# A change to a kernel

A Trainium2 kernel in raw Bass. Each change is traced through the code before it is run; then its result is given, and at the end why.

## The inputs

From the reference program:

~~~python
kernel_name = 'mk_audio_tower_d1_tok_audfeat4096_r4_644864'
~~~

The reference program's inputs, by name, type and shape:

~~~text
x: float32 [16, 64, 2048]
L0_tok_conv_in_w: float32 [128, 64, 7]
L0_tok_dw_w: float32 [128, 1, 5]
L0_tok_dw_b: float32 [128]
L0_tok_pw_w: float32 [128, 128, 1]
L0_tok_gn1_w: float32 [128]
L0_tok_gn1_b: float32 [128]
L0_tok_gn2_w: float32 [128]
L0_tok_gn2_b: float32 [128]
L0_attn_w_qa: float32 [1024, 384]
L0_attn_g_qa: float32 [384]
L0_attn_w_qb: float32 [384, 6144]
L0_attn_w_kva: float32 [1024, 192]
L0_attn_g_kva: float32 [128]
L0_attn_w_kvb: float32 [128, 8192]
L0_attn_w_o: float32 [4096, 1024]
L0_ffn_W_base: float32 [1024, 1024]
L0_ffn_b_base: float32 [1024]
L0_ffn_W_router: float32 [8, 1024]
L0_ffn_A: float32 [8, 16, 1024]
L0_ffn_B: float32 [8, 1024, 16]
~~~

## The kernel

This version passes the check below. Parts that the changes do not touch are left out, as marked.

~~~python
from contextlib import ExitStack
import concourse.bass as bass
from concourse import mybir
F32 = mybir.dt.float32
F16 = mybir.dt.float16
I32 = mybir.dt.int32
ALU = mybir.AluOpType
ACT = mybir.ActivationFunctionType
AX = mybir.AxisListType
B, CI, T, CH = 16, 64, 2048, 128
TAPS, PAD, DW_TAPS, DW_PAD = 7, 3, 5, 2
XW = T + 2 * PAD
PAIRS = (TAPS + 1) // 2
D = T // 2
P = 128
KT = D // P
QR, KVR, RD, NH = 384, 128, 64, 32
QT = QR // P
QK = RD + 128
TOK = B * CH
CHUNK = 512
# ... lines 22 to 26 left out
RAW_Q, RAW_K, RAW_V, RAW_O, RAW_R = 0, QR, QR + P, QR + 2 * P, QR + 2 * P + D
RAW = RAW_R + QT * RD
NE, RANK = 8, 16
HA = NE * RANK + NE
GN_EPS, LN_EPS, RMS_EPS = 1e-5, 1e-5, 1e-6
# ... lines 32 to 34 left out
CW_S = 2.0**12
LN_S, AW_S = 2.0**8, 2.0**8
QC_S, KC_S = 2.0**6, 2.0**6
KR_S, QRO_S = 2.0**7, 2.0**7
WP_S, WR_S, M_S = 2.0**9, 2.0**8, 2.0**10
QP_S = QC_S * WP_S / 2.0**7
PR_S = 2.0**12
O_S = 2.0**8
# ... lines 43 to 48 stand in the diff
        body(i, i % 2, lambda lag, i=i: 0 <= i - lag < B)
RSQRT_LINKS = 5
def wait_apart(eng, passed, *waits):
    for sem, value in waits:
        eng.wait_ge(sem, value)
    eng.sem_inc(passed, 1)
class Chain:
    def __init__(self, eng, sem, batch, per, passed=None):
        self.eng, self.sem, self.base, self.per, self.n = eng, sem, batch * per, per, 0
        self.passed = passed
    def __call__(self, ins, apart=True):
        self.n += 1
        assert self.n <= self.per
        ins.then_inc(self.sem, 1)
        if self.n < self.per and apart:
            if self.passed:
                wait_apart(self.eng, self.passed, (self.sem, self.base + self.n))
            else:
                self.eng.wait_ge(self.sem, self.base + self.n)
def rsqrt_by_power(pool, link, y, v, power, t):
    link(pool.tensor_tensor(y, v, power, ALU.pow))
    link(pool.tensor_tensor(t, y, y, ALU.mult))
    link(pool.tensor_tensor(t, t, v, ALU.mult))
# ... lines 72 to 78 stand in the diff
            return ctx.enter_context(nc.sbuf_tensor(name, shape, dt))
        def pb(name):
            return ctx.enter_context(nc.psum_tensor(name, [P, CHUNK], F32))
        def sem(name):
            return ctx.enter_context(nc.semaphore(name))
        x_f = keep["wide0"]
        x_h = [keep["wide1"][:, :].bitcast(F16)[:, i * XW:(i + 1) * XW] for i in range(2)]
        x_l = [sb(f"x_l{i}", [P, XW], F16) for i in range(2)]
        y1 = [sb(f"y1_{i}", [P, T]) for i in range(2)]
# ... lines 88 to 108 stand in the diff
            ("wc", 0, PAIRS * CH), ("pw", PAIRS * CH, CH), ("wqk", PAIRS * CH + CH, KT * (QR + KVR + RD)))}
        w_loaded = {n: sem(f"{n}_loaded") for n in ("wc", "pw", "wqk", "consts", "params", "gains")}
# ... lines 111 to 130 stand in the diff
        wqk_h = keep["wqk_h"][:, :].rearrange("p (k n) -> p k n", k=KT)
# ... lines 132 to 169 stand in the diff
            def weights_high(n, at=slice(None)):
# ... lines 171 to 208 stand in the diff
                    act.activation(g1[:, DW_PAD:DW_PAD + T], y1[1 - p][:, :], ACT.Gelu, bias=c12[:, 1:2],
                                   scale=c12[:, 0:1]).then_inc(gelu1_done, 1)
                if ok(0):
                    copy_y1(i, p, 2)
                if ok(HID):
# ... lines 214 to 225 stand in the diff
                    need(act, rms_step, b * RMS_STEPS, B * RMS_STEPS)
                    need(act, ss_done, b * 2, 2 * B)
                    act.activation(junk[:, :], q_ps[:, 0:QR], ACT.Square, scale=UN * QR ** -0.5,
                                   accum_out=ss[:, 0:1]).then_inc(ss_done, 1)
# ... lines 230 to 262 stand in the diff
            pool.memset(g1[:, DW_PAD + T:], 0.0).then_inc(zeroed, 1)
# ... lines 264 to 327 stand in the diff
            dve.memset(x_f[:, PAD - 1 + T:], 0.0).then_inc(zeroed_x, 1)
            def low(out, src, scale, high, done):
                dve.scalar_tensor_tensor(out=out, in0=src, scalar=scale, in1=high, op0=ALU.mult,
                                         op1=ALU.subtract).then_inc(done, 1)
            def weights_low(n, scale, at=slice(None), part=0):
                dve.wait_ge(w_hi[n], part + 1)
                low(keep[f"{n}_l"][:, at], raw[n][:, at], scale, keep[f"{n}_h"][:, at], w_lo[n])
# ... lines 335 to 341 stand in the diff
                link(dve.bn_aggr(out, bn))
                link(dve.scalar_tensor_tensor(out=out[:, 1:2], in0=out[:, 0:1], scalar=out[:, 0:1],
                                              in1=out[:, 1:2], op0=ALU.mult, op1=ALU.add))
            def tap(b, k):
                if k == 0:
                    dve.wait_ge(gelu1_done, b + 1)
                    need(dve, pw_done, b * 2, 2 * B)
                    dve.tensor_scalar(dw[:, :], g1[:, 0:2 * D:2], params[:, 0:1], params[:, 5:6],
                                      ALU.mult, ALU.add).then_inc(dw_step, 1)
                else:
                    dve.wait_ge(dw_step, b * DW_TAPS + k)
# ... lines 353 to 418 stand in the diff
                    stats1(i, p, 1)
# ... lines 420 to 519 stand in the diff
                    need(pe, st1_ready, i * 2, 2 * B)
                    need(pe, st2_ready, (i - HID) * 2 + 2, 2 * B)
# ... lines 522 to 559 stand in the diff
    register = eng.alloc_register(None)
    eng.reg_mov(register, value)
    return eng.snap(register, min_val=0, max_val=most)
class Round:
    def __init__(self, eng, t, parity=None):
        self.eng, self.t, self.known, self.kept = eng, t, isinstance(t, int), {}
# ... lines 566 to 590 left out
def attention_phase(nc, keep, raw_loaded, heads_d):
    with ExitStack() as ctx:
        def sb(name, shape, dt=F32):
            return ctx.enter_context(nc.sbuf_tensor(name, shape, dt))
        def pb(name, dt=F32):
            return ctx.enter_context(nc.psum_tensor(name, [P, CHUNK], dt))
        def sem(name):
            return ctx.enter_context(nc.semaphore(name))
# ... lines 599 to 613 left out
        s_ps, av_ps, out_ps = pb("s_ps"), pb("av_ps"), [pb("out_ps0"), pb("out_ps1")]
        start_banks = [prod_ps, s_ps, *out_ps]
        (prod_done, prod_hi, prod_lo, wr_hi, wr_lo, qp_done, qp_hi, qp_lo, rope_done, rot_step,
         z_hi, z_lo, zt_turned, sp_passed, s_done, max_step, exp_done, norm_step, p_hi, p_lo, p_turned,
         av_done, o_hi, o_lo, out_done, out_added) = (sem(n) for n in (
             "prod_done prod_hi prod_lo wr_hi wr_lo qp_done qp_hi qp_lo rope_done rot_step "
             "z_hi z_lo zt_turned sp_passed s_done max_step exp_done norm_step p_hi p_lo p_turned "
# ... lines 621 to 628 stand in the diff
            def run(t, more, parity=None):
                def at(k):
                    if isinstance(t, int) and not 0 <= t + k < ROUNDS:
# ... lines 632 to 638 left out
        def _(sp):
            def turn_rope(s):
                waits = [(z_lo, s + 1)]
                if not isinstance(s, int) or s >= 1:
                    waits.append((s_done, s))
# ... lines 644 to 686 left out
            def load(h, p):
                act.dma_start(raws[p][:, 0:RAW], heads_d[bass.ds(h, 1), :, :].rearrange("a p n -> (a p) n")
                              ).then_inc(raw_loaded[p], 16)
# ... lines 690 to 729 left out
            def low(out, src, scale, high, done):
                dve.scalar_tensor_tensor(out=out, in0=src, scalar=scale, in1=high, op0=ALU.mult,
                                         op1=ALU.subtract).then_inc(done, 1)
# ... lines 733 to 823 left out
        def _(pe):
# ... lines 825 to 913 left out
            def body(before, now, after, more):
                operands = score_operands(now, 0)
                for j in range(QUAD):
# ... lines 917 to 930 left out
                    if j < QUAD - 1:
                        operands = score_operands(now, j + 1)
                    if more and j:
# ... lines 934 to 946 stand in the diff
def ffn_phase(nc, keep, wb_d, ha_d, lb_d, bias_d, out_d):
    with ExitStack() as ctx:
        def sb(name, shape, dt=F32):
            return ctx.enter_context(nc.sbuf_tensor(name, shape, dt))
        def pb(name):
            return ctx.enter_context(nc.psum_tensor(name, [P, CHUNK], F32))
        def sem(name):
            return ctx.enter_context(nc.semaphore(name))
# ... lines 955 to 959 left out
        bias = sb("bias", [P, D])
        hid = sb("hid2", [P, D])
        hid_h, hid_l = sb("hid_h", [P, D], F16), sb("hid_l", [P, D], F16)
        ht_h = [sb(f"fht_h{i}", [P, KT, P], F16) for i in range(2)]
        ht_l = [sb(f"fht_l{i}", [P, KT, P], F16) for i in range(2)]
        result = [sb(f"result{i}", [P, D]) for i in range(2)]
        bn, st, cf, v = sb("fbn", [P, 2, 6]), sb("fst", [P, 2]), sb("fcf", [P, 2]), sb("fv", [P, 3])
# ... lines 967 to 988 left out
        resid, ident = keep["resid"], keep["consts"][:, 0:P]
        UN = 1.0 / (LN_S * AW_S)
# ... lines 991 to 1011 left out
            def body(i, p, ok):
                if ok(-1):
                    turn(i, 1 - p)
                if ok(0):
                    store(i, p)
# ... lines 1017 to 1075 left out
            def low(out, src, scale, high, done):
                dve.scalar_tensor_tensor(out=out, in0=src, scalar=scale, in1=high, op0=ALU.mult,
                                         op1=ALU.subtract).then_inc(done, 1)
# ... lines 1079 to 1150 left out
        def _(pe):
            def body(i, p, ok):
# ... lines 1153 to 1181 left out
                if ok(0):
# ... lines 1183 to 1185 left out
                    for hf in range(2):
                        sl = slice(hf * CHUNK, (hf + 1) * CHUNK)
# ... lines 1188 to 1193 left out
def build(nc, x_d, wc_d, pw_d, wqk_d, rows_d, params_d, consts_d, heads_d, wb_d, ha_d, lb_d, bias_d, out_d):
    nc.disable_value_cache = True
    with ExitStack() as whole:
        def make(ctx, shapes):
            return {n: ctx.enter_context(nc.sbuf_tensor(n, list(s), dt)) for n, s, dt in shapes}
# ... lines 1199 to 1206 stand in the diff
                keep.update(make(first, [
                    ("params", (P, 10), F32), ("gains", (P, QR + KVR), F32),
                    ("wc_h", (P, PAIRS * CH), F16), ("wc_l", (P, PAIRS * CH), F16),
# ... lines 1210 to 1227 left out
    wc = taps.reshape(CH, CI, PAIRS, 2).transpose(3, 1, 2, 0).reshape(P, PAIRS * CH)
    wqk = np.concatenate([a["attn_w_qa"], a["attn_w_kva"]], axis=1)
    wqk = wqk.reshape(KT, P, QR + KVR + RD).transpose(1, 0, 2).reshape(P, -1)
    params = np.concatenate([a["tok_dw_w"][:, 0, :], np.stack([a[f"tok_{n}"] for n in (
        "dw_b", "gn1_w", "gn1_b", "gn2_w", "gn2_b")], axis=1)], axis=1)
# ... lines 1233 to 1256 left out
~~~

## The check

Each version is built for the chip and then run in the instruction-level simulator with its race detector on. The run must end, and the outputs must be finite and agree with the reference within bounds. A version can fail by a data race, a semaphore race, a deadlock, NaN or inf, wrong values, a read of memory that it has not written, or a refusal by the build. The simulator fills memory that was never written with NaN and refuses most reads of bytes that still belong to an earlier tile. The race detector takes semaphore waits and drains, with what follows from them, as order. Queue order serves between TensorE's matmuls and transposes, except in the row-tile case below; on another engine it does not order a compute instruction's write after an earlier compute instruction's read, whatever the distance. It also counts as data races, when nothing orders them, two engines on one PSUM bank and 32-partition quadrant, reads included; two matmuls from different row tiles of one tiling mode into one bank and quadrant; and two Pool instructions in which different Q7 cores both read or both write the same 16 partitions, the cores being counted from each operand's start partition. A wait on an engine's compute instruction covers its earlier compute instructions. Most reads of SBUF or PSUM bytes last written under another tensor's name are refused, padding included.

## Change 1, to the kernel above

~~~diff
--- before.py
+++ after.py
@@ -43,6 +43,7 @@
 HW_S, LB_S = 2.0**8, 2.0**8
 GN_SCALE = CW_S
 assert QP_S * KC_S == KR_S * QRO_S
+assert QC_S == KC_S
 assert HW_S * LB_S == LN_S * AW_S
 def pipeline(eng, body, first, lags, steady, unroll=2):
     for i in range(first, B + max(lags)):
@@ -72,7 +73,7 @@
     link(pool.tensor_scalar(t, t, -0.5, 1.5, ALU.mult, ALU.add))
     link(pool.tensor_tensor(y, y, t, ALU.mult))
 def token_phase(nc, keep, raw_loaded, x_d, wc_d, wqk_d, pw_d, rows_d, params_d, consts_d, heads_d):
-    AHEAD, MID, HID, PROJ, TAIL = -2, 1, 2, 3, 4
+    AHEAD, MID, HID, PROJ, TAIL, LOW = -1, 1, 2, 3, 4, 5
     LAST = B - 1
     with ExitStack() as ctx:
         def sb(name, shape, dt=F32):
@@ -88,21 +89,23 @@
         g1 = sb("g1", [P, T + 2 * DW_PAD])
         dw = sb("dw", [P, D])
         hid = sb("hid", [P, D])
-        ht_h, ht_l = sb("ht_h", [P, D], F16), sb("ht_l", [P, D], F16)
-        q_g, k_g, k_n = sb("q_g", [P, QR]), sb("k_g", [P, KVR]), sb("k_n", [P, KVR])
-        diag = sb("diag", [P, P])
+        hid2 = sb("hid_hl", [P, 2 * D], F16)
+        ht = sb("ht", [P, 2 * KT, P], F16)
+        q_g, k_g = sb("q_g", [P, QR]), sb("k_g", [P, KVR])
         kr_a, kr_b, kr2 = sb("kr_a", [P, RD]), sb("kr_b", [P, RD]), sb("kr2", [P, 2 * RD])
+        lat2 = sb("lat2", [P, 2, QR + 2 * RD], F16)
         bn1, bn2, bn3 = sb("bn1", [P, 4, 6]), sb("bn2", [P, 2, 6]), sb("bn3", [P, 2, 6])
         st = sb("st", [P, 4])
         s = sb("s", [P, 4])
         half = sb("half", [P, 2])
-        msq, gv, gy, gt, c12 = (sb(n, [P, w]) for n, w in (("msq", 2), ("gv", 2), ("gy", 2), ("gt", 2), ("c12", 4)))
+        msq, gv, gy, yg, gt, c12 = (sb(n, [P, w]) for n, w in (
+            ("msq", 2), ("gv", 2), ("gy", 2), ("yg", 2), ("gt", 2), ("c12", 4)))
         st3 = sb("st3", [P, 2])
-        lv, ly, lt, lc = (sb(n, [P, 1]) for n in ("lv", "ly", "lt", "lc"))
+        lv, ly, lt, lc, lm = (sb(n, [P, 1]) for n in ("lv", "ly", "lt", "lc", "lm"))
         junk = sb("junk", [P, QR], F16)
         ss, rv, ry, rt, nrm, rinv = (sb(n, [P, 2]) for n in ("ss", "rv", "ry", "rt", "nrm", "rinv"))
-        conv_ps = [pb("conv_ps0"), pb("conv_ps1")]
-        stat_ps, turn_ps = pb("stat_ps"), pb("turn_ps")
+        conv_ps = [pb("conv_ps0"), pb("conv_ps1"), pb("conv_ps2")]
+        stat_ps = pb("stat_ps")
         pw_ps = [pb("pw_ps0"), pb("pw_ps1")]
         q_ps, kv_ps = pb("q_ps"), pb("kv_ps")
         raw = {n: keep["resid"][:, (B - 6) * D + at:(B - 6) * D + at + width] for n, at, width in (
@@ -111,20 +114,20 @@
         w_hi, w_lo = {n: sem(f"{n}_hi") for n in ("wc", "wqk")}, {n: sem(f"{n}_lo") for n in ("wc", "wqk")}
         quarter = KT * (QR + KVR + RD) // 4
         QUARTERS = [slice(k * quarter, (k + 1) * quarter) for k in range(4)]
-        (pool_passed, dve_passed, zeroed, zeroed_x, x_loaded, x_hi, x_lo, conv_done, y1_copied, bn1_done,
-         st1_ready, st2_ready, stat_done, s_copied, gn_step, gelu1_done, dw_step, pw_scaled, pw_done,
-         bn2_done, gelu2_done, bn3_step, ln_step, hid_done, ht_done, ht_hi, ht_lo, proj_done, ss_done,
-         rms_step, rinv_done, q_taken, diag_done, kn_done, kr_step, tail1_done, tail2_done, t1_hi, t1_lo,
-         kc_hi, kc_lo, t2_hi, t2_lo) = (sem(n) for n in (
-             "pool_passed dve_passed zeroed zeroed_x x_loaded x_hi x_lo conv_done y1_copied bn1_done "
-             "st1_ready st2_ready stat_done s_copied gn_step gelu1_done dw_step pw_scaled pw_done "
-             "bn2_done gelu2_done bn3_step ln_step hid_done ht_done ht_hi ht_lo proj_done ss_done "
-             "rms_step rinv_done q_taken diag_done kn_done kr_step tail1_done tail2_done t1_hi t1_lo "
-             "kc_hi kc_lo t2_hi t2_lo").split())
+        (pool_passed, dve_passed, sp_passed, zeroed, zeroed_x, head_loaded, head_hi, head_lo, x_loaded, x_hi,
+         x_lo, conv_done, y1_copied, bn1_done, st1_ready, st2_ready, stat_done, s_copied, gn_step, gelu1_done,
+         dw_step, pw_scaled, pw_done, bn2_done, gelu2_done, bn3_step, ln_step, hid_done, hid_hi, hid_lo,
+         hid_turned, proj_done, ss_done, rms_step, rinv_done, q_taken, kr_step, lat_hi, lat_lo, kc_hi, kc_lo,
+         lat_turned, kc_turned) = (sem(n) for n in (
+             "pool_passed dve_passed tsp_passed zeroed zeroed_x head_loaded head_hi head_lo x_loaded x_hi "
+             "x_lo conv_done y1_copied bn1_done st1_ready st2_ready stat_done s_copied gn_step gelu1_done "
+             "dw_step pw_scaled pw_done bn2_done gelu2_done bn3_step ln_step hid_done hid_hi hid_lo "
+             "hid_turned proj_done ss_done rms_step rinv_done q_taken kr_step lat_hi lat_lo kc_hi kc_lo "
+             "lat_turned kc_turned").split())
         ZEROED = 5
-        GN_STEPS, LN_STEPS, RMS_STEPS = 11, 8, 8
+        GN_STEPS, LN_STEPS, RMS_STEPS, KR_STEPS = 11, 8, 7, 5
         params, gains, resid = keep["params"], keep["gains"], keep["resid"]
-        ident = keep["consts"][:, 0:P]
+        lat, kc = keep["lat"], keep["kc"]
         cos, sin = keep["consts"][:, P:P + RD], keep["consts"][:, P + RD:P + 2 * RD]
         wc_h = keep["wc_h"][:, :].rearrange("p (m c) -> p m c", m=PAIRS)
         wc_l = keep["wc_l"][:, :].rearrange("p (m c) -> p m c", m=PAIRS)
@@ -132,38 +135,57 @@
         wqk_l = keep["wqk_l"][:, :].rearrange("p (k n) -> p k n", k=KT)
         GN1 = 6
         UN = 1.0 / (LN_S * AW_S)
-        lags = list(range(AHEAD, TAIL + 1))
+        HEAD = 2 * CHUNK + 8
+        lags = list(range(AHEAD, LOW + 1))
         block = ctx.enter_context(nc.Block())
         def need(eng, sem, value, most):
-            if isinstance(value, int):
-                value = min(value, most)
-                if value <= 0:
-                    return
-            eng.wait_ge(sem, value)
+            value = min(value, most)
+            if value > 0:
+                eng.wait_ge(sem, value)
         @block.sync
         def _(sp):
-            def load(b):
-                sp.dma_start(x_f[0:CI, PAD:PAD + T], x_d[bass.ds(b, 1), :, :].rearrange("a c t -> (a c) t")
-                             ).then_inc(x_loaded, 16)
-                sp.dma_start(x_f[CI:P, PAD - 1:PAD - 1 + T],
-                             x_d[bass.ds(b, 1), :, :].rearrange("a c t -> (a c) t")).then_inc(x_loaded, 16)
+            def load(b, lo, hi, done):
+                xs = x_d[b:b + 1, :, :].rearrange("a c t -> (a c) t")
+                for rows, pad in ((slice(0, CI), PAD), (slice(CI, P), PAD - 1)):
+                    at = slice(max(lo - pad, 0), min(hi - pad, T))
+                    sp.dma_start(x_f[rows, at.start + pad:at.stop + pad], xs[:, at]).then_inc(done, 16)
+            def body(i, p, ok):
+                if ok(PROJ):
+                    b = i - PROJ
+                    sp.wait_ge(hid_lo, b + 1)
+                    need(sp, proj_done, b, B)
+                    sp.dma_start_transpose(ht[:, :, :], hid2[:, :]).then_inc(hid_turned, 16)
+                if ok(LOW):
+                    b = i - LOW
+                    sp.wait_ge(lat_lo, b * 2 + 2)
+                    sp.dma_start_transpose(lat[:, 0:8, b * P:(b + 1) * P],
+                                           lat2[:, :, :].rearrange("p a n -> p (a n)")).then_inc(lat_turned, 16)
+                    sp.wait_ge(kc_lo, b + 1)
+                    sp.dma_start_transpose(lat[:, 8:10, b * P:(b + 1) * P],
+                                           kc[:, b * 2 * P:(b + 1) * 2 * P]).then_inc(kc_turned, 16)
+                if ok(-2) and i >= -1:
+                    sp.wait_ge(x_hi, i + 2)
+                    sp.wait_ge(x_lo, i + 2)
+                    load(i + 2, 0, XW, x_loaded)
+                if i == B - 2:
+                    sp.wait_ge(x_hi, B)
+                    sp.wait_ge(x_lo, B)
+                    sp.dma_start(keep["wide0"][:, 0:RAW], heads_d[0, :, :]).then_inc(raw_loaded[0], 16)
+                if i == B:
+                    sp.wait_ge(conv_done, 4 * B)
+                    sp.dma_start(keep["wide1"][:, 0:RAW], heads_d[1, :, :]).then_inc(raw_loaded[1], 16)
+            sp.wait_ge(zeroed_x, 2)
+            load(0, 0, HEAD, head_loaded)
             sp.dma_start(raw["wc"], wc_d).then_inc(w_loaded["wc"], 16)
-            sp.wait_ge(zeroed_x, 2)
-            load(0)
+            load(0, HEAD, XW, x_loaded)
             sp.dma_start(keep["params"][:, :], params_d).then_inc(w_loaded["params"], 16)
             sp.dma_start(raw["pw"], pw_d).then_inc(w_loaded["pw"], 16)
             sp.dma_start(raw["wqk"], wqk_d).then_inc(w_loaded["wqk"], 16)
             sp.dma_start(keep["consts"][:, :], consts_d).then_inc(w_loaded["consts"], 16)
             sp.dma_start(keep["gains"][:, :], rows_d.partition_broadcast(P)).then_inc(w_loaded["gains"], 16)
-            with sp.Fori(1, B) as b:
-                sp.wait_ge(x_hi, b)
-                sp.wait_ge(x_lo, b)
-                load(b)
-            sp.wait_ge(x_hi, B)
-            sp.wait_ge(x_lo, B)
-            sp.dma_start(keep["wide0"][:, 0:RAW], heads_d[0, :, :]).then_inc(raw_loaded[0], 16)
-            sp.wait_ge(conv_done, 4 * B)
-            sp.dma_start(keep["wide1"][:, 0:RAW], heads_d[1, :, :]).then_inc(raw_loaded[1], 16)
+            pipeline(sp, body, -1, lags, LOW)
+            sp.wait_ge(lat_turned, B * 16)
+            sp.wait_ge(kc_turned, B * 16)
         @block.scalar
         def _(act):
             scales = {"wc": CW_S, "wqk": AW_S}
@@ -171,38 +193,44 @@
                 act.wait_ge(w_loaded[n], 16)
                 act.activation(keep[f"{n}_h"][:, at], raw[n][:, at], ACT.Copy, scale=scales[n]
                                ).then_inc(w_hi[n], 1)
-            def x_high(b, p):
+            def x_high(b):
+                p = b % 2
+                at = slice(None)
+                if b == 0:
+                    act.wait_ge(head_loaded, 32)
+                    act.activation(x_h[0][:, 0:HEAD], x_f[:, 0:HEAD], ACT.Copy).then_inc(head_hi, 1)
+                    weights_high("wc")
+                    at = slice(HEAD, XW)
                 act.wait_ge(x_loaded, b * 32 + 32)
                 need(act, conv_done, b * 4 - 4, 4 * B)
-                act.activation(x_h[p][:, :], x_f[:, :], ACT.Copy).then_inc(x_hi, 1)
+                act.activation(x_h[p][:, at], x_f[:, at], ACT.Copy).then_inc(x_hi, 1)
             def copy_y1(i, p, c):
                 act.wait_ge(conv_done, i * 4 + (c + 1))
                 if c == 0:
                     need(act, gelu1_done, i - 1, B)
-                act.activation(y1[p][:, c * CHUNK:(c + 1) * CHUNK], conv_ps[c % 2][:, :], ACT.Copy
+                act.activation(y1[p][:, c * CHUNK:(c + 1) * CHUNK], conv_ps[(i * 4 + c) % 3][:, :], ACT.Copy
                                ).then_inc(y1_copied, 1)
-                if isinstance(i, int) and i == 1:
+                if i == 1:
                     weights_high("wqk", QUARTERS[c])
-            def hidden_high(b, hf):
-                act.wait_ge(ht_done, b * 2 + (hf + 1))
-                if hf == 0:
-                    need(act, proj_done, b, B)
-                act.activation(ht_h[:, hf * CHUNK:(hf + 1) * CHUNK], turn_ps[:, :], ACT.Copy,
-                               scale=LN_S).then_inc(ht_hi, 1)
             def body(i, p, ok):
-                if isinstance(i, int) and i == 0:
+                if ok(PROJ):
+                    b = i - PROJ
+                    act.wait_ge(ln_step, b * LN_STEPS + LN_STEPS)
+                    need(act, hid_lo, b, B)
+                    act.activation(hid[:, :], resid[:, b * D:(b + 1) * D], ACT.Identity, bias=lc[:, 0:1],
+                                   scale=ly[:, 0:1]).then_inc(hid_done, 1)
+                    act.wait_ge(hid_done, b + 1)
+                    need(act, hid_turned, b * 16, B * 16)
+                    act.activation(hid2[:, 0:D], hid[:, :], ACT.Copy, scale=LN_S).then_inc(hid_hi, 1)
+                if i == 0:
                     act.wait_ge(w_loaded["pw"], 16)
                     act.activation(keep["pw"][:, :], raw["pw"], ACT.Copy, scale=GN_SCALE).then_inc(pw_scaled, 1)
                 if ok(0):
                     copy_y1(i, p, 0)
-                if isinstance(i, int) and i == 0:
-                    x_high(1, 1)
-                if ok(PROJ):
-                    hidden_high(i - PROJ, 0)
+                if ok(AHEAD):
+                    x_high(i - AHEAD)
                 if ok(0):
                     copy_y1(i, p, 1)
-                if ok(PROJ):
-                    hidden_high(i - PROJ, 1)
                 if ok(MID):
                     act.wait_ge(gn_step, i * GN_STEPS)
                     need(act, dw_step, (i - MID) * DW_TAPS, B * DW_TAPS)
@@ -214,12 +242,19 @@
                     b = i - HID
                     act.wait_ge(gn_step, i * GN_STEPS)
                     for hf in range(2):
-                        act.activation(resid[:, bass.ds(b * D + hf * CHUNK, CHUNK)], pw_ps[hf][:, :],
+                        act.activation(resid[:, b * D + hf * CHUNK:b * D + (hf + 1) * CHUNK], pw_ps[hf][:, :],
                                        ACT.Gelu, bias=c12[:, 3:4], scale=c12[:, 2:3]).then_inc(gelu2_done, 1)
                 if ok(0):
                     copy_y1(i, p, 3)
-                if ok(AHEAD) and (not isinstance(i, int) or i != -1):
-                    x_high(i - AHEAD, p)
+                if ok(TAIL):
+                    b = i - TAIL
+                    act.wait_ge(rinv_done, b + 1)
+                    act.wait_ge(kr_step, b * KR_STEPS + KR_STEPS)
+                    need(act, lat_turned, b * 16, B * 16)
+                    act.activation(lat2[:, 0, 0:QR], q_g[:, :], ACT.Copy, scale=rinv[:, 0:1]).then_inc(lat_hi, 1)
+                    act.activation(lat2[:, 0, QR:], kr2[:, :], ACT.Copy, scale=QC_S).then_inc(lat_hi, 1)
+                    act.activation(kc[:, b * 2 * P:b * 2 * P + P], k_g[:, :], ACT.Copy, scale=rinv[:, 1:2]
+                                   ).then_inc(kc_hi, 1)
                 if ok(PROJ):
                     b = i - PROJ
                     act.wait_ge(proj_done, b + 1)
@@ -230,33 +265,8 @@
                     act.wait_ge(ss_done, b * 2 + 1)
                     act.activation(junk[:, 0:KVR], kv_ps[:, 0:KVR], ACT.Square, scale=UN * KVR ** -0.5,
                                    accum_out=ss[:, 1:2]).then_inc(ss_done, 1)
-                if ok(TAIL):
-                    b = i - TAIL
-                    act.wait_ge(kn_done, b + 1)
-                    act.activation(keep["kc_h"][:, bass.ds(b * P, P)], k_n[:, :], ACT.Copy, scale=KC_S
-                                   ).then_inc(kc_hi, 1)
-                if ok(TAIL):
-                    b = i - TAIL
-                    act.wait_ge(tail1_done, b + 1)
-                    act.activation(keep["qct_h"][:, :, bass.ds(b * P, P)],
-                                   turn_ps[:, 0:QR].rearrange("p (k n) -> p k n", k=QT),
-                                   ACT.Copy, scale=QC_S).then_inc(t1_hi, 1)
-                    act.activation(keep["kct_h"][:, bass.ds(b * P, P)], turn_ps[:, QR:QR + P],
-                                   ACT.Copy, scale=KC_S).then_inc(t1_hi, 1)
-                if ok(HID):
-                    b = i - HID
-                    act.wait_ge(ln_step, b * LN_STEPS + LN_STEPS)
-                    need(act, ht_done, b * 2, 2 * B)
-                    act.activation(hid[:, :], resid[:, bass.ds(b * D, D)], ACT.Identity, bias=lc[:, 0:1],
-                                   scale=ly[:, 0:1]).then_inc(hid_done, 1)
-                if ok(TAIL):
-                    b = i - TAIL
-                    act.wait_ge(tail2_done, b + 1)
-                    act.activation(keep["kr_h"][:, bass.ds(b * P, P)], turn_ps[:, 0:P], ACT.Copy,
-                                   scale=KR_S * UN).then_inc(t2_hi, 1)
-            weights_high("wc")
             act.wait_ge(zeroed, ZEROED)
-            pipeline(act, body, AHEAD, lags, TAIL)
+            pipeline(act, body, -1, lags, LOW)
         @block.gpsimd
         def _(pool):
             pool.memset(g1[:, 0:DW_PAD], 0.0).then_inc(zeroed, 1)
@@ -264,64 +274,74 @@
             pool.memset(st[:, :], 1.0).then_inc(zeroed, 1)
             pool.memset(half[:, :], -0.5).then_inc(zeroed, 1)
             pool.memset(keep["mean_mat"][:, :], 1.0 / P).then_inc(zeroed, 1)
-            def x_low(b, p):
+            def x_low(b):
                 wait_apart(pool, pool_passed, (x_hi, b + 1))
+                p = b % 2
                 pool.tensor_tensor(x_l[p][:, :], x_f[:, :], x_h[p][:, :], ALU.subtract).then_inc(x_lo, 1)
             def group_norms(i):
                 waits = [(s_copied, i)]
-                if not isinstance(i, int) or i >= 2:
-                    waits.append((gelu1_done, i - MID if not isinstance(i, int) else min(i - MID, B)))
-                if not isinstance(i, int) or i >= 3:
+                if i >= 2:
+                    waits.append((gelu1_done, min(i - MID, B)))
+                if i >= 3:
                     waits.append((gelu2_done, i * 2 - 2 * HID))
                 wait_apart(pool, pool_passed, *waits)
                 link = Chain(pool, gn_step, i - 1, GN_STEPS, pool_passed)
                 mean, sq = s[:, 0:4:2], s[:, 1:4:2]
+                scale, bias = c12[:, 0:4:2], c12[:, 1:4:2]
                 link(pool.tensor_tensor(msq[:, :], mean, mean, ALU.mult))
                 link(pool.tensor_tensor(msq[:, :], sq, msq[:, :], ALU.subtract))
                 link(pool.tensor_scalar(gv[:, :], msq[:, :], 0.0, GN_EPS * GN_SCALE ** 2, ALU.max, ALU.add))
-                rsqrt_by_power(pool, link, gy[:, :], gv[:, :], half[:, :], gt[:, :])
-                scale, bias = c12[:, 0:4:2], c12[:, 1:4:2]
-                link(pool.tensor_tensor(scale, gy[:, :], params[:, GN1:GN1 + 4:2], ALU.mult))
+                link(pool.tensor_tensor(gy[:, :], gv[:, :], half[:, :], ALU.pow))
+                link(pool.tensor_tensor(yg[:, :], gy[:, :], params[:, GN1:GN1 + 4:2], ALU.mult), apart=False)
+                link(pool.tensor_tensor(gt[:, :], gy[:, :], gy[:, :], ALU.mult))
+                link(pool.tensor_tensor(gt[:, :], gt[:, :], gv[:, :], ALU.mult))
+                link(pool.tensor_scalar(gt[:, :], gt[:, :], -0.5, 1.5, ALU.mult, ALU.add))
+                link(pool.tensor_tensor(scale, yg[:, :], gt[:, :], ALU.mult))
                 link(pool.tensor_tensor(msq[:, :], mean, scale, ALU.mult))
                 link(pool.tensor_tensor(bias, params[:, GN1 + 1:GN1 + 4:2], msq[:, :], ALU.subtract))
                 assert link.n == GN_STEPS
             def latent_scales(b):
                 waits = [(ss_done, b * 2 + 2)]
-                if not isinstance(b, int) or b >= 1:
+                if b >= 1:
                     waits.append((rinv_done, b))
                 wait_apart(pool, pool_passed, *waits)
                 link = Chain(pool, rms_step, b, RMS_STEPS, pool_passed)
                 link(pool.tensor_scalar(rv[:, :], ss[:, :], 1e-30, None, ALU.max))
-                rsqrt_by_power(pool, link, ry[:, :], rv[:, :], half[:, :], rt[:, :])
-                link(pool.tensor_tensor(nrm[:, :], rv[:, :], ry[:, :], ALU.mult))
-                link(pool.tensor_scalar(nrm[:, :], nrm[:, :], LN_S * AW_S, RMS_EPS * LN_S * AW_S,
+                link(pool.tensor_tensor(ry[:, :], rv[:, :], half[:, :], ALU.pow))
+                link(pool.tensor_tensor(rv[:, :], rv[:, :], ry[:, :], ALU.mult))
+                link(pool.tensor_tensor(rt[:, :], rv[:, :], ry[:, :], ALU.mult))
+                link(pool.tensor_scalar(rt[:, :], rt[:, :], -0.5, 1.5, ALU.mult, ALU.add))
+                link(pool.tensor_tensor(nrm[:, :], rv[:, :], rt[:, :], ALU.mult))
+                link(pool.tensor_scalar(nrm[:, :], nrm[:, :], LN_S * AW_S / QC_S, RMS_EPS * LN_S * AW_S / QC_S,
                                         ALU.mult, ALU.add))
                 assert link.n == RMS_STEPS
             def layer_norm(b):
                 waits = [(bn3_step, b * 3 + 3)]
-                if not isinstance(b, int) or b >= 1:
+                if b >= 1:
                     waits.append((hid_done, b))
                 wait_apart(pool, pool_passed, *waits)
                 link = Chain(pool, ln_step, b, LN_STEPS, pool_passed)
                 link(pool.tensor_scalar(lv[:, :], st3[:, 1:2], LN_EPS, None, ALU.add))
-                rsqrt_by_power(pool, link, ly[:, :], lv[:, :], half[:, 0:1], lt[:, :])
-                link(pool.tensor_tensor(lc[:, :], st3[:, 0:1], ly[:, :], ALU.mult))
-                link(pool.tensor_scalar(lc[:, :], lc[:, :], -1.0, None, ALU.mult))
+                link(pool.tensor_tensor(ly[:, :], lv[:, :], half[:, 0:1], ALU.pow))
+                link(pool.tensor_scalar(lm[:, :], st3[:, 0:1], -1.0, None, ALU.mult), apart=False)
+                link(pool.tensor_tensor(lt[:, :], ly[:, :], ly[:, :], ALU.mult))
+                link(pool.tensor_tensor(lt[:, :], lt[:, :], lv[:, :], ALU.mult))
+                link(pool.tensor_scalar(lt[:, :], lt[:, :], -0.5, 1.5, ALU.mult, ALU.add))
+                link(pool.tensor_tensor(ly[:, :], ly[:, :], lt[:, :], ALU.mult))
+                link(pool.tensor_tensor(lc[:, :], lm[:, :], ly[:, :], ALU.mult))
                 assert link.n == LN_STEPS
             def body(i, p, ok):
-                if isinstance(i, int) and i == 0:
-                    x_low(1, 1)
                 if ok(MID) or ok(HID):
                     group_norms(i)
+                if ok(AHEAD) and i >= 0:
+                    x_low(i - AHEAD)
                 if ok(TAIL):
                     latent_scales(i - TAIL)
                 if ok(HID):
                     layer_norm(i - HID)
-                if ok(AHEAD) and (not isinstance(i, int) or i >= 0):
-                    x_low(i - AHEAD, p)
             pool.wait_ge(zeroed, ZEROED)
             pool.wait_ge(w_loaded["params"], 16)
-            pipeline(pool, body, AHEAD, lags, TAIL)
+            pipeline(pool, body, -1, lags, LOW)
         @block.vector
         def _(dve):
             dve.memset(x_f[:, 0:PAD], 0.0).then_inc(zeroed_x, 1)
@@ -335,7 +355,7 @@
             def stats1(i, p, c):
                 dve.wait_ge(y1_copied, i * 4 + (c + 1))
                 dve.bn_stats(bn1[:, c, :], y1[p][:, c * CHUNK:(c + 1) * CHUNK]).then_inc(bn1_done, 1)
-                if isinstance(i, int) and i == 1:
+                if i == 1:
                     weights_low("wqk", AW_S, QUARTERS[c], c)
             def mean_and_square(ready, b, out, bn):
                 link = Chain(dve, ready, b, 2)
@@ -353,66 +373,59 @@
                     dve.scalar_tensor_tensor(out=dw[:, :], in0=g1[:, k:k + 2 * D - 1:2],
                                              scalar=params[:, k:k + 1], in1=dw[:, :],
                                              op0=ALU.mult, op1=ALU.add).then_inc(dw_step, 1)
-            def hidden_low(b, hf):
-                dve.wait_ge(ht_hi, b * 2 + (hf + 1))
-                sl = slice(hf * CHUNK, (hf + 1) * CHUNK)
-                low(ht_l[:, sl], turn_ps[:, :], LN_S, ht_h[:, sl], ht_lo)
             def take_latents(b):
                 dve.wait_ge(ss_done, b * 2 + 2)
-                need(dve, tail1_done, b, B)
-                need(dve, kn_done, b, B)
+                HR = RD // 2
+                KR = UN * KR_S / QC_S
+                for out, src, table in ((kr_a[:, :], kv_ps[:, KVR:KVR + RD], cos),
+                                        (kr_b[:, 0:HR], kv_ps[:, KVR + HR:KVR + RD], sin[:, 0:HR]),
+                                        (kr_b[:, HR:RD], kv_ps[:, KVR:KVR + HR], sin[:, HR:RD])):
+                    dve.scalar_tensor_tensor(out=out, in0=src, scalar=KR, in1=table, op0=ALU.mult,
+                                             op1=ALU.mult).then_inc(kr_step, 1)
+                need(dve, lat_lo, b * 2, 2 * B)
+                need(dve, kc_lo, b, B)
                 dve.tensor_tensor(q_g[:, :], q_ps[:, 0:QR], gains[:, 0:QR], ALU.mult).then_inc(q_taken, 1)
                 dve.tensor_tensor(k_g[:, :], kv_ps[:, 0:KVR], gains[:, QR:QR + KVR], ALU.mult
                                   ).then_inc(q_taken, 1)
-                HR = RD // 2
-                need(dve, kr_step, b * 5, 5 * B)
-                dve.tensor_tensor(kr_a[:, :], kv_ps[:, KVR:KVR + RD], cos, ALU.mult).then_inc(kr_step, 1)
-                dve.tensor_tensor(kr_b[:, 0:HR], kv_ps[:, KVR + HR:KVR + RD], sin[:, 0:HR], ALU.mult
-                                  ).then_inc(kr_step, 1)
-                dve.tensor_tensor(kr_b[:, HR:RD], kv_ps[:, KVR:KVR + HR], sin[:, HR:RD], ALU.mult
-                                  ).then_inc(kr_step, 1)
             def add_rotary(b):
-                dve.wait_ge(kr_step, b * 5 + 3)
-                need(dve, tail2_done, b, B)
-                for half in range(2):
-                    dve.tensor_tensor(kr2[:, half * RD:(half + 1) * RD], kr_a[:, :], kr_b[:, :], ALU.add
+                dve.wait_ge(kr_step, b * KR_STEPS + 3)
+                for hf in range(2):
+                    dve.tensor_tensor(kr2[:, hf * RD:(hf + 1) * RD], kr_a[:, :], kr_b[:, :], ALU.add
                                       ).then_inc(kr_step, 1)
-            def latent_norms(b):
-                dve.wait_ge(rms_step, b * RMS_STEPS + RMS_STEPS)
-                need(dve, kn_done, b, B)
-                dve.reciprocal(rinv[:, :], nrm[:, :]).then_inc(rinv_done, 1)
-                dve.wait_ge(rinv_done, b + 1)
-                dve.wait_ge(q_taken, b * 2 + 2)
-                need(dve, tail1_done, b, B)
-                need(dve, kc_lo, b, B)
-                dve.tensor_scalar(diag[:, :], ident, rinv[:, 0:1], None, ALU.mult).then_inc(diag_done, 1)
-                dve.tensor_scalar(k_n[:, :], k_g[:, :], rinv[:, 1:2], None, ALU.mult).then_inc(kn_done, 1)
+            def latents_low(b):
+                dve.wait_ge(lat_hi, b * 2 + 2)
+                dve.wait_ge(kc_hi, b + 1)
+                low(lat2[:, 1, 0:QR], q_g[:, :], rinv[:, 0:1], lat2[:, 0, 0:QR], lat_lo)
+                low(lat2[:, 1, QR:], kr2[:, :], QC_S, lat2[:, 0, QR:], lat_lo)
+                at = b * 2 * P
+                low(kc[:, at + P:at + 2 * P], k_g[:, :], rinv[:, 1:2], kc[:, at:at + P], kc_lo)
             def body(i, p, ok):
-                if isinstance(i, int) and i == -1:
+                if i == -1:
+                    dve.wait_ge(head_hi, 1)
+                    dve.tensor_tensor(x_l[0][:, 0:HEAD], x_f[:, 0:HEAD], x_h[0][:, 0:HEAD], ALU.subtract
+                                      ).then_inc(head_lo, 1)
+                    weights_low("wc", CW_S)
                     dve.wait_ge(x_hi, 1)
-                    dve.tensor_tensor(x_l[0][:, :], x_f[:, :], x_h[0][:, :], ALU.subtract).then_inc(x_lo, 1)
-                if isinstance(i, int) and i == 2:
+                    dve.tensor_tensor(x_l[0][:, HEAD:], x_f[:, HEAD:], x_h[0][:, HEAD:], ALU.subtract
+                                      ).then_inc(x_lo, 1)
+                if i == 2:
                     for n in ("consts", "gains"):
                         dve.wait_ge(w_loaded[n], 16)
-                if ok(HID):
-                    b = i - HID
-                    for hf in range(2):
-                        dve.wait_ge(pw_done, b * 2 + (hf + 1))
-                        dve.bn_stats(bn2[:, hf, :], pw_ps[hf][:, :]).then_inc(bn2_done, 1)
-                    wait_apart(dve, dve_passed, (bn2_done, b * 2 + 2), (stat_done, i - 1))
-                    mean_and_square(st2_ready, b, st[:, 2:4], bn2[:, :, :])
                 if ok(MID) or ok(HID):
                     dve.wait_ge(stat_done, i)
                     need(dve, gn_step, (i - 1) * GN_STEPS, (LAST + HID) * GN_STEPS)
                     dve.tensor_copy(s[:, :], stat_ps[:, 0:4]).then_inc(s_copied, 1)
+                if ok(PROJ):
+                    b = i - PROJ
+                    dve.wait_ge(hid_hi, b + 1)
+                    need(dve, hid_turned, b * 16, B * 16)
+                    low(hid2[:, D:2 * D], hid[:, :], LN_S, hid2[:, 0:D], hid_lo)
+                if ok(LOW):
+                    latents_low(i - LOW)
                 if ok(TAIL):
                     take_latents(i - TAIL)
-                if ok(PROJ):
-                    hidden_low(i - PROJ, 0)
                 if ok(0):
                     stats1(i, p, 0)
-                if ok(PROJ):
-                    hidden_low(i - PROJ, 1)
                 if ok(TAIL):
                     add_rotary(i - TAIL)
                 if ok(0):
@@ -420,100 +433,84 @@
                 if ok(MID):
                     for k in range(DW_TAPS):
                         tap(i - MID, k)
-                if ok(0):
-                    stats1(i, p, 2)
-                if ok(TAIL):
-                    latent_norms(i - TAIL)
                 if ok(HID):
                     b = i - HID
                     dve.wait_ge(gelu2_done, b * 2 + 2)
                     for hf in range(2):
-                        dve.bn_stats(bn3[:, hf, :], resid[:, bass.ds(b * D + hf * CHUNK, CHUNK)]
+                        dve.bn_stats(bn3[:, hf, :], resid[:, b * D + hf * CHUNK:b * D + (hf + 1) * CHUNK]
                                      ).then_inc(bn3_step, 1)
                     waits = [(bn3_step, b * 3 + 2)]
-                    if not isinstance(b, int) or b >= 1:
+                    if b >= 1:
                         waits.append((ln_step, b * LN_STEPS))
                     wait_apart(dve, dve_passed, *waits)
                     dve.bn_aggr(st3[:, :], bn3[:, :, :]).then_inc(bn3_step, 1)
-                if ok(0):
+                if ok(TAIL):
+                    b = i - TAIL
+                    dve.wait_ge(rms_step, b * RMS_STEPS + RMS_STEPS)
+                    dve.reciprocal(rinv[:, :], nrm[:, :]).then_inc(rinv_done, 1)
+                if ok(0):
+                    stats1(i, p, 2)
                     stats1(i, p, 3)
                     waits = [(bn1_done, i * 4 + 4)]
-                    if not isinstance(i, int) or i >= 1:
+                    if i >= 1:
                         waits.append((stat_done, i))
                     wait_apart(dve, dve_passed, *waits)
                     mean_and_square(st1_ready, i, st[:, 0:2], bn1[:, :, :])
-                if ok(TAIL):
-                    b = i - TAIL
-                    dve.wait_ge(t1_hi, b * 2 + 2)
-                    low(keep["qct_l"][:, :, bass.ds(b * P, P)],
-                        turn_ps[:, 0:QR].rearrange("p (k n) -> p k n", k=QT), QC_S,
-                        keep["qct_h"][:, :, bass.ds(b * P, P)], t1_lo)
-                    low(keep["kct_l"][:, bass.ds(b * P, P)], turn_ps[:, QR:QR + P], KC_S,
-                        keep["kct_h"][:, bass.ds(b * P, P)], t1_lo)
-                    dve.wait_ge(kc_hi, b + 1)
-                    low(keep["kc_l"][:, bass.ds(b * P, P)], k_n[:, :], KC_S,
-                        keep["kc_h"][:, bass.ds(b * P, P)], kc_lo)
-                if ok(TAIL):
-                    b = i - TAIL
-                    dve.wait_ge(t2_hi, b + 1)
-                    low(keep["kr_l"][:, bass.ds(b * P, P)], turn_ps[:, 0:P], KR_S * UN,
-                        keep["kr_h"][:, bass.ds(b * P, P)], t2_lo)
-            weights_low("wc", CW_S)
+                if ok(MID):
+                    b = i - MID
+                    for hf in range(2):
+                        dve.wait_ge(pw_done, b * 2 + (hf + 1))
+                        dve.bn_stats(bn2[:, hf, :], pw_ps[hf][:, :]).then_inc(bn2_done, 1)
+                    wait_apart(dve, dve_passed, (bn2_done, b * 2 + 2), (stat_done, i))
+                    mean_and_square(st2_ready, b, st[:, 2:4], bn2[:, :, :])
             dve.wait_ge(zeroed, ZEROED)
             dve.wait_ge(w_loaded["params"], 16)
-            pipeline(dve, body, -1, lags, TAIL)
+            pipeline(dve, body, -1, lags, LOW)
         @block.tensor
         def _(pe):
             def conv(i, p, c):
-                if c == 0:
+                if i == 0 and c < 2:
+                    pe.wait_ge(head_hi, 1)
+                else:
                     pe.wait_ge(x_hi, i + 1)
-                need(pe, y1_copied, i * 4 + (c - 1), 4 * B)
+                need(pe, y1_copied, i * 4 + (c - 2), 4 * B)
                 n = 0
                 for w, x in ((wc_h, x_h), (wc_l, x_h), (wc_h, x_l)):
-                    if x is x_l and c == 0:
-                        pe.wait_ge(x_lo, i + 1)
+                    if x is x_l:
+                        if i == 0 and c < 2:
+                            pe.wait_ge(head_lo, 1)
+                        else:
+                            pe.wait_ge(x_lo, i + 1)
                     for m in range(PAIRS):
                         lo = c * CHUNK + 2 * m
-                        last = pe.matmul(conv_ps[c % 2][:, :], w[:, m, :], x[p][:, lo:lo + CHUNK],
+                        last = pe.matmul(conv_ps[(i * 4 + c) % 3][:, :], w[:, m, :], x[p][:, lo:lo + CHUNK],
                                          start=n == 0, stop=n == 3 * PAIRS - 1)
                         n += 1
                 last.then_inc(conv_done, 1)
-            def turn_hidden(b, hf):
-                if hf == 0:
-                    pe.wait_ge(hid_done, b + 1)
-                    need(pe, t2_lo, b - 1, B)
-                need(pe, ht_lo, b * 2 + hf, 2 * B)
-                for k in range(4):
-                    last = pe.transpose(turn_ps[:, k * P:(k + 1) * P],
-                                        hid[:, (4 * hf + k) * P:(4 * hf + k + 1) * P], ident)
-                last.then_inc(ht_done, 1)
             def pointwise(b):
                 pe.wait_ge(dw_step, b * DW_TAPS + DW_TAPS)
                 need(pe, gelu2_done, b * 2, 2 * B)
                 for hf in range(2):
                     pe.matmul(pw_ps[hf][:, :], keep["pw"][:, :], dw[:, hf * CHUNK:(hf + 1) * CHUNK],
                               start=True, stop=True).then_inc(pw_done, 1)
-            def project(b, hf):
-                if hf == 0:
-                    need(pe, q_taken, b * 2, 2 * B)
-                    need(pe, kr_step, b * 5 - 2, 5 * B)
-                pe.wait_ge(ht_lo, b * 2 + (hf + 1))
-                for k in range(hf * (KT // 2), (hf + 1) * (KT // 2)):
-                    for n, (h, w) in enumerate(((ht_h, wqk_h), (ht_h, wqk_l), (ht_l, wqk_h))):
-                        lhs = h[:, k * P:(k + 1) * P]
+            def project(b):
+                need(pe, q_taken, b * 2, 2 * B)
+                need(pe, kr_step, b * KR_STEPS - 2, KR_STEPS * B)
+                pe.wait_ge(hid_turned, b * 16 + 16)
+                for k in range(KT):
+                    for n, (h, w) in enumerate(((0, wqk_h), (0, wqk_l), (KT, wqk_h))):
+                        lhs = ht[:, h + k, :]
                         first, end = k == 0 and n == 0, k == KT - 1 and n == 2
                         pe.matmul(q_ps[:, 0:QR], lhs, w[:, k, 0:QR], start=first, stop=end)
                         last = pe.matmul(kv_ps[:, 0:KVR + RD], lhs, w[:, k, QR:QR + KVR + RD],
                                          start=first, stop=end)
-                if hf:
-                    last.then_inc(proj_done, 1)
+                last.then_inc(proj_done, 1)
             def body(i, p, ok):
-                if isinstance(i, int) and i == 1:
+                if i == 1:
                     pe.wait_ge(zeroed, ZEROED)
                     pe.wait_ge(pw_scaled, 1)
-                if isinstance(i, int) and i == 3:
+                if i == 3:
                     pe.wait_ge(w_lo["wqk"], 4)
-                    pe.wait_ge(w_loaded["consts"], 16)
                 if ok(0):
                     conv(i, p, 0)
                 if ok(MID) or ok(HID):
@@ -522,38 +519,16 @@
                     need(pe, s_copied, i - 1, LAST + HID)
                     pe.matmul(stat_ps[:, 0:4], keep["mean_mat"][:, :], st[:, :], start=True, stop=True
                               ).then_inc(stat_done, 1)
-                if ok(PROJ):
-                    turn_hidden(i - PROJ, 0)
                 if ok(0):
                     conv(i, p, 1)
-                if ok(PROJ):
-                    turn_hidden(i - PROJ, 1)
-                if ok(0):
                     conv(i, p, 2)
-                if ok(PROJ):
-                    project(i - PROJ, 0)
-                if ok(0):
                     conv(i, p, 3)
                 if ok(PROJ):
-                    project(i - PROJ, 1)
-                if ok(TAIL):
-                    b = i - TAIL
-                    pe.wait_ge(diag_done, b + 1)
-                    pe.wait_ge(kn_done, b + 1)
-                    need(pe, ht_lo, b * 2 + 4, 2 * B)
-                    for k in range(QT):
-                        pe.matmul(turn_ps[:, k * P:(k + 1) * P], q_g[:, k * P:(k + 1) * P], diag[:, :],
-                                  start=True, stop=True)
-                    pe.transpose(turn_ps[:, QR:QR + P], k_n[:, :], ident).then_inc(tail1_done, 1)
+                    project(i - PROJ)
                 if ok(MID):
                     pointwise(i - MID)
-                if ok(TAIL):
-                    b = i - TAIL
-                    pe.wait_ge(kr_step, b * 5 + 5)
-                    pe.wait_ge(t1_lo, b * 2 + 2)
-                    pe.transpose(turn_ps[:, 0:P], kr2[:, :], ident).then_inc(tail2_done, 1)
             pe.wait_ge(w_lo["wc"], 1)
-            pipeline(pe, body, 0, lags, TAIL)
+            pipeline(pe, body, 0, lags, LOW)
 def fresh(eng, value, most):
     if isinstance(value, int):
         return value
@@ -621,8 +596,9 @@
              "av_done o_hi o_lo out_done out_added").split())
         resid = keep["resid"]
         cos, sin = keep["consts"][:, P:P + RD], keep["consts"][:, P + RD:P + 2 * RD]
-        qct_h, qct_l, kct_h, kct_l = keep["qct_h"], keep["qct_l"], keep["kct_h"], keep["kct_l"]
-        kc_h, kc_l, kr_h, kr_l = keep["kc_h"], keep["kc_l"], keep["kr_h"], keep["kr_l"]
+        lat, kc = keep["lat"], keep["kc"]
+        qct_h, qct_l = lat[:, 0:QT, :], lat[:, QT + 1:2 * QT + 1, :]
+        kr_h, kr_l, kct_h, kct_l = (lat[:, n, :] for n in (QT, 2 * QT + 1, 2 * QT + 2, 2 * QT + 3))
         EXP_SCALE = QK ** -0.5 / (QP_S * KC_S)
         block = ctx.enter_context(nc.Block())
         def rounds(eng, start, body):
@@ -934,13 +910,13 @@
                         products(now.t + HEADS, now.parity, j - 1, prod_ps, (now.t + HEADS) * 3 + (j - 1))
                     if before or j:
                         pe.wait_ge(o_lo, s)
-                    at = bass.ds(now.tok + j * P, P)
+                    at, at_l = (slice(n, n + P) for n in (2 * (now.tok + j * P), 2 * (now.tok + j * P) + P))
                     probs_h, probs_l = (turned[:, at, :].rearrange("p h n -> p (h n)")
                                         for at in (slice(0, HEADS), slice(HEADS, 2 * HEADS)))
                     pe.wait_ge(p_turned, s * 16 + 16)
-                    pe.matmul(av_ps[:, :], kc_h[:, at], probs_h, start=True, stop=False)
-                    pe.matmul(av_ps[:, :], kc_l[:, at], probs_h, start=False, stop=False)
-                    pe.matmul(av_ps[:, :], kc_h[:, at], probs_l, start=False, stop=True).then_inc(av_done, 1)
+                    pe.matmul(av_ps[:, :], kc[:, at], probs_h, start=True, stop=False)
+                    pe.matmul(av_ps[:, :], kc[:, at_l], probs_h, start=False, stop=False)
+                    pe.matmul(av_ps[:, :], kc[:, at], probs_l, start=False, stop=True).then_inc(av_done, 1)
                 if not after:
                     outputs(now, QUAD - 1)
             rounds(pe, start, body)
@@ -1199,8 +1175,7 @@
         keep = make(whole, [("resid", (P, B * D), F32), ("consts", (P, P + 2 * RD), F32),
                             ("mean_mat", (P, P), F32)])
         with ExitStack() as first_two:
-            latents = [("qct", (P, QT, TOK)), ("kct", (P, TOK)), ("kc", (P, TOK)), ("kr", (P, TOK))]
-            keep.update(make(first_two, [(f"{n}_{part}", s, F16) for n, s in latents for part in "hl"]))
+            keep.update(make(first_two, [("lat", (P, 2 * (QT + 1) + 2, TOK), F16), ("kc", (P, 2 * TOK), F16)]))
             keep.update(make(first_two, [(f"wide{i}", (P, XW), F32) for i in range(2)]))
             raw_loaded = [first_two.enter_context(nc.semaphore(f"raw_loaded{i}")) for i in range(2)]
             with ExitStack() as first:
~~~

### Trace

1. Hunks in order.
 - An assert `QC_S == KC_S`. `AHEAD` becomes -1, and `LOW` = 5 is added.
 - Buffers: `ht_h/ht_l/k_n/diag` go. `hid2`, `ht`, `lat2`, `yg`, `lm` come. `conv_ps` has three banks, and `turn_ps` goes.
 - Semaphores: `head_*`, `hid_hi/lo/turned`, `lat_*`, `kc_turned` are new. `RMS_STEPS` is 7.
 - SP: split first load, unrolled loop, three DMA transposes per batch.
 - Act: head split of `x_high`, hidden moved to `PROJ`, latents into `lat2`/`kc`.
 - Pool: reordered chains with two `apart=False` links.
 - DVE: `hid2` low, `latents_low`, scaled rotary, `bn2` moved to `MID`.
 - PE: conv over three banks, no transposes, one `project`.
 - Attention: views of `lat`, and `kc` with doubled offsets. `build`: `lat` and `kc` allocations.

2. PSUM is 3 + 1 + 2 + 2 = 8 banks, all of them.
 SBUF kept bytes per partition: 65536 + 1024 + 512 + 49152 (`lat` 40960, `kc` 8192) + 16432 + 40 + 2048 + 2048 + 512 + 18432 = 155736, taking the unprinted weight entries at the widths of their `raw` slices.
 Phase bytes: `x_l` 8216, `y1` 16384, `g1` 8208, `dw`, `hid`, `hid2`, `ht` 16384, `q_g/k_g` 2048, `kr` 1024, `lat2` 2048, `bn` 192, small 172, `junk` 768, which is 55444.
 The total is 211180 against about 212992 (the Trainium skill's SBUF page gives about 208 KiB usable). Rounding each to 32 bytes adds about 630, and to 64 about 1500. It still fits, narrowly.

3. First load. `HEAD` = 1032. Rows 0:64 write columns 3:1032 and rows 64:128 write 2:1032. The second part writes 1032:2051 and 1032:2050. The pads come from memsets behind `zeroed_x` 2.
 Conv chunk 1 reads at most column 512 + 6 + 512 = 1030, inside the head. Chunks 2 and 3 wait `x_hi` 1 and `x_lo` 1.
 Can load(1) overwrite the head early? SP waits `x_hi` 1 and `x_lo` 1, and both follow the head instructions on their engines. Closed.
 `x_lo` has two incrementers, DVE then Pool. Pool's first needs `x_hi` 2, hence load(1), hence `x_lo` 1, so they are ordered.

4. Conv banks. Chunk n = 4i+c uses bank n%3 and waits `y1_copied` >= n-2, so chunk n-3 has been evacuated. For i=5, c=1: chunk 21, bank 0, wait 19, which covers chunk 18. Act copies the same index.
 `x_h[p]` for b waits `conv_done` 4b-4, so batch b-2 has been read. `x_l` follows `x_hi` b+1, which carries that order.

5. Chain counts. GN: `msq, msq, gv, gy, yg, gt, gt, gt, scale, msq, bias` = 11. RMS: `rv, ry, rv, rt, rt, nrm, nrm` = 7. LN: `lv, ly, lm, lt, lt, lt, ly, lc` = 8.
 Does skipping the wait after `yg` or `lm` leave a hazard? The next link reads `gy` (or `ly`), already waited for, and writes another buffer. The wait after it is at base+6 (or base+4), which needs both increments.
 `scale` = yg·(1.5 − 0.5·v·y²) and `nrm` = v·y·(1.5 − 0.5·v·y²), both right.

6. Statistics. At DVE iteration i the `bn2` of batch i-1 is taken last, with `(stat_done, i)` guarding `st[:, 2:4]`. PE iteration i+1 waits `st2_ready` 2(i-1)+2, which is that batch. At i=1 the PE uses the memset ones. At i=17 both needs cap at 32.
 Does `bn3` lose its order after the previous `bn_aggr`? At iteration i, DVE waited `hid_hi` for batch i-3. Act waited `ln_step`, and Pool waited `bn3_step` 3(i-3)+3. Closed by that chain.

7. Hidden. Act writes `hid` after `hid_lo` b, and `hid2[:, 0:D]` after `hid_done` b+1 and `hid_turned` 16b. DVE writes the other half after `hid_hi` and `hid_turned`. SP transposes after `hid_lo` b+1 and `proj_done` b. `project` waits 16b+16.
 `ht` block k is the high part and KT+k the low, as `lhs = ht[:, h + k, :]` reads.

8. Rotary. The old `need(dve, kr_step, b * 5, ...)` is gone. Can `kr_a` be rewritten while `add_rotary(b-1)` still reads it? `latents_low(b-1)` stands earlier in the same iteration and waits `lat_hi`. Act increments that only after `kr_step` 5(b-1)+5. Ordered.
 The scale is UN·KR_S/QC_S times QC_S, as before.
 PE waits `q_taken` 2b and `kr_step` 5b-2, so all PSUM reads of batch b-1 are done. DVE's PSUM reads follow both Act squares through `ss_done` 2b+2.

9. Latents. Act reads `q_g, k_g, rinv` after `rinv_done` b+1, which follows `q_taken` on DVE, and reads `kr2` after `kr_step` 5b+5. `latents_low` reads the same in the next iteration. DVE then overwrites only after `lat_lo` 2b and `kc_lo` b, and the Act reads are covered by `kc_hi`. The reciprocal comes later still. `lat2` is guarded by `lat_turned` 16b.
 `rinv` carries QC_S through `LN_S * AW_S / QC_S`, equal to KC_S by the assert.
 Per-partition scale on an ACTIVATE is an operand the ScalarE page describes, and every operand starts at partition 0.

10. Layout. `lat2` has 1024 columns, eight blocks: 0–2 q high, 3 kr high, 4–6 q low, 7 kr low. `kc` gives 8 and 9. The views 0:QT, QT+1:2QT+1, QT, 2QT+1, 2QT+2, 2QT+3 match.
 `kc` high for batch b is at 256b and low at 256b+128. The reader uses 2(tok+jP) and +P. The slice has computed ends; whether `now.tok` is a run-time value is not printed.
 All token-phase transposes sit on SP, and SP waits both totals, 256, before the phase ends. The Trainium skill's DMA page warns only about two streams, and here there is one.

11. Deadlock, iteration i in the middle. PE conv 0 needs iteration i-1's `x_hi` and copies. `stat` needs DVE's and PE's iteration i-1. DVE copies `s`, and Pool's group norm follows. Act's hidden step needs `ln_step` of Pool iteration i-1.
 `project(i-3)` needs SP's transpose and DVE's `take_latents(i-4)`. That waits only on `ss_done` from Act iteration i-1 and its own lows.
 DVE's `rms_step` wait needs Pool past `x_low(i+1)`, hence Act's `x_high(i+1)`, hence SP's load in iteration i-1. Act's `lat_turned` needs SP's `LOW` of iteration i, fed by DVE before its stats. DVE's final `pw_done` wait follows `project`.
 No edge returns. The last trip, i=20, finishes batch 15 in `LOW`. Heads load 0 at i=14 waits 16 and 16, and load 1 at i=16 waits `conv_done` 64.

12. Forecast: a pass. The riskiest new access is the unguarded `kr_a`/`kr_b` write, closed by `act.wait_ge(kr_step, b * KR_STEPS + KR_STEPS)` ahead of `lat_hi`. Residual risk lies in the narrow SBUF margin and in how the builder takes the strided transpose outputs.

Verdict before the run: it passes the check (chance of passing: 83 in 100).

### Result

The version passed the check. It also gave the right result on a Trainium2 chip.

## Why change 1 passed

A near version failed with a data race:

~~~text
RaceCondition: Single-core race (core 0)
WRITE(q_g) without proper synchronization with prior op READ(q_g) which is DVE instruction #101, but this WRITE is only synchronized with DVE instructions through #98.
Prior Instruction I-2383 : DVE TensorScalarPtr wait:S[kc_hi]>=1 out=[dt.float16@lat2_set+512:[[1024, 128], [1, 384]]] in=[dt.float32@q_g_set:[[384, 128], [1, 384]], dt.float32@rinv_set:[[2, 128], [1, 1]], dt.float16@lat2_set:[[1024, 128], [1, 384]]] op0=AluOpType.mult reverse0=False op1=AluOpType.subtract reverse1=False apply_transpose=False is_tensor_scalar_addr=False is_scalar_tensor_tensor=True is_tensor_tensor_scan=False negate_second_output=False  update:S[lat_lo]++1
[cut]
~~~

From that version to this one:

~~~diff
--- before.py
+++ after.py
@@ -376,7 +376,4 @@
             def take_latents(b):
                 dve.wait_ge(ss_done, b * 2 + 2)
-                dve.tensor_tensor(q_g[:, :], q_ps[:, 0:QR], gains[:, 0:QR], ALU.mult).then_inc(q_taken, 1)
-                dve.tensor_tensor(k_g[:, :], kv_ps[:, 0:KVR], gains[:, QR:QR + KVR], ALU.mult
-                                  ).then_inc(q_taken, 1)
                 HR = RD // 2
                 KR = UN * KR_S / QC_S
@@ -386,4 +383,9 @@
                     dve.scalar_tensor_tensor(out=out, in0=src, scalar=KR, in1=table, op0=ALU.mult,
                                              op1=ALU.mult).then_inc(kr_step, 1)
+                need(dve, lat_lo, b * 2, 2 * B)
+                need(dve, kc_lo, b, B)
+                dve.tensor_tensor(q_g[:, :], q_ps[:, 0:QR], gains[:, 0:QR], ALU.mult).then_inc(q_taken, 1)
+                dve.tensor_tensor(k_g[:, :], kv_ps[:, 0:KVR], gains[:, QR:QR + KVR], ALU.mult
+                                  ).then_inc(q_taken, 1)
             def add_rotary(b):
                 dve.wait_ge(kr_step, b * KR_STEPS + 3)
~~~

An easy place to break is the reuse of `q_g` and `k_g` on DVE. `latents_low(b-1)` reads both in its `low` calls. In the same iteration `take_latents(b)` follows and writes both. The rule is the check's: outside TensorE, queue order does not order a compute instruction's write after an earlier compute instruction's read, so a wait or an explicit drain is required.

The lines that keep it right are `need(dve, lat_lo, b * 2, 2 * B)` and `need(dve, kc_lo, b, B)`, directly ahead of the two writes. `lat_lo` 2b covers the read of `q_g`; `kc_lo` b covers the last `low`, which reads `k_g`.

The near version wrote `q_g` straight after `dve.wait_ge(ss_done, b * 2 + 2)`, with neither wait. Its message names the read: DVE instruction #101, `q_g` and `rinv` in, `lat2` out, waiting `kc_hi` 1 and incrementing `lat_lo`. That is the first `low` of batch 0. The write was ordered only through #98. The message does not print the writing instruction; it is likely `take_latents(1)`.

Moving the writes below the rotary products also lets those three products go before the new waits. They need neither wait: `kr_a` and `kr_b` are ordered by `kr_step` 5b, through Act's `lat_hi`.

The trace in hindsight. The forecast was right. Step 9 decided it: "DVE then overwrites only after `lat_lo` 2b and `kc_lo` b" is the very order that the near version lacked. Step 10's "warns only about two streams" is too narrow: that page also warns against remote writes beside a DMA transpose, though the printed code issues none. Step 12 ranked the `kr_a`/`kr_b` write as riskiest; that write is ordered as step 8 says, while the near run broke on `q_g`, which step 9 had already closed. The pass settles two doubts: the 211180-byte total fits, and the builder takes the transposes into `lat`. Step 2 rested on left-out weight entries, and step 10 on `now.tok`, whose definition is not printed.

To carry over. When a change makes a later DVE instruction read a buffer that the next batch's DVE instruction overwrites, check that a wait that covers the read, directly or through another engine, or an explicit drain stands before the write; under this check DVE queue order does not supply that order.
